# The gated residual term ga·h of the mLSTM branch: a ScalarE pre-scaled copy of hT and TensorE transposes in place of the diagonal matmuls

A Trainium2 kernel in raw Bass, reviewed for correctness before it was run.

## The reference

~~~python
import numpy as np
import jax
import jax.numpy as jnp
def _softmax(x, axis=-1):
    return jax.nn.softmax(x, axis=axis)
def _gelu(x):
    return jax.nn.gelu(x, approximate=True)
def _silu(x):
    return jax.nn.silu(x)
def _sigmoid(x):
    return jax.nn.sigmoid(x)
def _layernorm(x, axis=-1, eps=1e-05):
    m = jnp.mean(x, axis=axis, keepdims=True)
    v = jnp.var(x, axis=axis, keepdims=True)
    return (x - m) / jnp.sqrt(v + eps)
def _scatter_add(tgt, idx, src, axis=0):
    return tgt.at[idx].add(src)
def _segment_sum(src, seg, n):
    return jax.ops.segment_sum(src, seg, n)
kernel_name = 'mk_adaln_d1_jaxref_r8_9a4510'
def setup_inputs(seed: int=0):
    np.random.seed(seed)
    _w = jnp.asarray
    def _L0_attn_setup():
        import jax, jax.numpy as jnp
        import numpy as np
        D_MODEL = 128
        D_HEAD = 64
        EPS = 1e-06
        def _forward(x, norm_w, Wq, Wk, Wv, wi_w, wi_b, wf_w, wf_b, Wo, bo, Wout):
            B, T, d_model = x.shape
            d = Wq.shape[0]
            scale = 1.0 / jnp.sqrt(jnp.asarray(d, x.dtype))
            normed = x * jax.lax.rsqrt(jnp.mean(x * x, axis=-1, keepdims=True) + EPS) * norm_w
            q = jnp.einsum('btm,dm->btd', normed, Wq) * scale
            k = jnp.einsum('btm,dm->btd', normed, Wk) * scale
            v = jnp.einsum('btm,dm->btd', normed, Wv)
            zi = jnp.einsum('btm,m->bt', normed, wi_w[0]) + wi_b[0]
            zf = jnp.einsum('btm,m->bt', normed, wf_w[0]) + wf_b[0]
            o = jax.nn.sigmoid(jnp.einsum('btm,dm->btd', normed, Wo) + bo)
            qT = jnp.moveaxis(q, 1, 0)
            kT = jnp.moveaxis(k, 1, 0)
            vT = jnp.moveaxis(v, 1, 0)
            ziT = jnp.moveaxis(zi, 1, 0)
            zfT = jnp.moveaxis(zf, 1, 0)
            oT = jnp.moveaxis(o, 1, 0)
            C0 = jnp.zeros((B, d, d), x.dtype)
            n0 = jnp.zeros((B, d), x.dtype)
            m0 = jnp.full((B,), -jnp.inf, x.dtype)
            def step(carry, inp):
                C, n, m = carry
                q_t, k_t, v_t, zi_t, zf_t, o_t = inp
                m_t = jnp.maximum(zf_t + m, zi_t)
                i_p = jnp.exp(zi_t - m_t)
                f_p = jnp.exp(zf_t + m - m_t)
                C_t = f_p[:, None, None] * C + i_p[:, None, None] * (v_t[:, :, None] * k_t[:, None, :])
                n_t = f_p[:, None] * n + i_p[:, None] * k_t
                Cq = jnp.einsum('bij,bj->bi', C_t, q_t)
                denom = jnp.maximum(jnp.abs(jnp.sum(n_t * q_t, axis=-1, keepdims=True)), 1.0)
                h = o_t * Cq / denom
                return ((C_t, n_t, m_t), h)
            (C_f, n_f, m_f), hT = jax.lax.scan(step, (C0, n0, m0), (qT, kT, vT, ziT, zfT, oT))
            h = jnp.moveaxis(hT, 0, 1)
            out = x + jnp.einsum('btd,md->btm', h, Wout)
            return out
        key = jax.random.key(seed)
        ks = jax.random.split(key, 12)
        s = 0.02
        B, T = (8, 256)
        return {'x': jax.random.normal(ks[0], (B, T, D_MODEL), dtype=jnp.float32), 'norm_w': jnp.ones((D_MODEL,), dtype=jnp.float32), 'Wq': jax.random.normal(ks[1], (D_HEAD, D_MODEL), dtype=jnp.float32) * s, 'Wk': jax.random.normal(ks[2], (D_HEAD, D_MODEL), dtype=jnp.float32) * s, 'Wv': jax.random.normal(ks[3], (D_HEAD, D_MODEL), dtype=jnp.float32) * s, 'wi_w': jax.random.normal(ks[4], (1, D_MODEL), dtype=jnp.float32) * s, 'wi_b': jnp.zeros((1,), dtype=jnp.float32), 'wf_w': jax.random.normal(ks[5], (1, D_MODEL), dtype=jnp.float32) * s, 'wf_b': jnp.zeros((1,), dtype=jnp.float32), 'Wo': jax.random.normal(ks[6], (D_HEAD, D_MODEL), dtype=jnp.float32) * s, 'bo': jnp.zeros((D_HEAD,), dtype=jnp.float32), 'Wout': jax.random.normal(ks[7], (D_MODEL, D_HEAD), dtype=jnp.float32) * s}
    _L0_attn_in = _L0_attn_setup()
    def _L0_ffn_setup():
        import jax, jax.numpy as jnp
        import numpy as np
        HIDDEN = 128
        NUM_EXPERTS = 8
        TOP_K = 2
        B, S = (4, 128)
        key = jax.random.key(seed)
        ks = jax.random.split(key, 8)
        H, E = (HIDDEN, NUM_EXPERTS)
        sc = lambda fan_in: 1.0 / np.sqrt(fan_in)
        x = jax.random.normal(ks[0], (B, S, H), dtype=jnp.float32)
        Wr = jax.random.uniform(ks[1], (H, E), minval=-sc(H), maxval=sc(H), dtype=jnp.float32)
        br = jax.random.uniform(ks[2], (E,), minval=-sc(H), maxval=sc(H), dtype=jnp.float32)
        W1 = jax.random.uniform(ks[3], (E, H, 2 * H), minval=-sc(H), maxval=sc(H), dtype=jnp.float32)
        b1 = jax.random.uniform(ks[4], (E, 2 * H), minval=-sc(H), maxval=sc(H), dtype=jnp.float32)
        W2 = jax.random.uniform(ks[5], (E, 2 * H, H), minval=-sc(2 * H), maxval=sc(2 * H), dtype=jnp.float32)
        b2 = jax.random.uniform(ks[6], (E, H), minval=-sc(2 * H), maxval=sc(2 * H), dtype=jnp.float32)
        return {'x': x, 'Wr': Wr, 'br': br, 'W1': W1, 'b1': b1, 'W2': W2, 'b2': b2}
    _L0_ffn_in = _L0_ffn_setup()
    _L0_c = _w((lambda *s: np.random.randn(*s).astype(np.float32) * 0.05)(8, 128))
    _L0_wmod = _w((lambda *s: np.random.randn(*s).astype(np.float32) * 0.05)(128, 6 * 128) * 128 ** (-0.5))
    _d = {'L0_attn_x': _L0_attn_in['x'], 'L0_attn_norm_w': _L0_attn_in['norm_w'], 'L0_attn_Wq': _L0_attn_in['Wq'], 'L0_attn_Wk': _L0_attn_in['Wk'], 'L0_attn_Wv': _L0_attn_in['Wv'], 'L0_attn_wi_w': _L0_attn_in['wi_w'], 'L0_attn_wi_b': _L0_attn_in['wi_b'], 'L0_attn_wf_w': _L0_attn_in['wf_w'], 'L0_attn_wf_b': _L0_attn_in['wf_b'], 'L0_attn_Wo': _L0_attn_in['Wo'], 'L0_attn_bo': _L0_attn_in['bo'], 'L0_attn_Wout': _L0_attn_in['Wout'], 'L0_ffn_Wr': _L0_ffn_in['Wr'], 'L0_ffn_br': _L0_ffn_in['br'], 'L0_ffn_W1': _L0_ffn_in['W1'], 'L0_ffn_b1': _L0_ffn_in['b1'], 'L0_ffn_W2': _L0_ffn_in['W2'], 'L0_ffn_b2': _L0_ffn_in['b2'], 'L0_c': _L0_c, 'L0_wmod': _L0_wmod}
    _x0 = _d['L0_attn_x']
    _d['L0_attn_x'] = jax.random.normal(jax.random.fold_in(jax.random.key(seed), 1), (8, 512, 128), dtype=_x0.dtype)
    del _x0
    return _d
def reference(L0_attn_x, L0_attn_norm_w, L0_attn_Wq, L0_attn_Wk, L0_attn_Wv, L0_attn_wi_w, L0_attn_wi_b, L0_attn_wf_w, L0_attn_wf_b, L0_attn_Wo, L0_attn_bo, L0_attn_Wout, L0_ffn_Wr, L0_ffn_br, L0_ffn_W1, L0_ffn_b1, L0_ffn_W2, L0_ffn_b2, L0_c, L0_wmod):
    def _L0_attn_ref(x, norm_w, Wq, Wk, Wv, wi_w, wi_b, wf_w, wf_b, Wo, bo, Wout):
        import jax, jax.numpy as jnp
        import numpy as np
        D_MODEL = 128
        D_HEAD = 64
        EPS = 1e-06
        def _forward(x, norm_w, Wq, Wk, Wv, wi_w, wi_b, wf_w, wf_b, Wo, bo, Wout):
            B, T, d_model = x.shape
            d = Wq.shape[0]
            scale = 1.0 / jnp.sqrt(jnp.asarray(d, x.dtype))
            normed = x * jax.lax.rsqrt(jnp.mean(x * x, axis=-1, keepdims=True) + EPS) * norm_w
            q = jnp.einsum('btm,dm->btd', normed, Wq) * scale
            k = jnp.einsum('btm,dm->btd', normed, Wk) * scale
            v = jnp.einsum('btm,dm->btd', normed, Wv)
            zi = jnp.einsum('btm,m->bt', normed, wi_w[0]) + wi_b[0]
            zf = jnp.einsum('btm,m->bt', normed, wf_w[0]) + wf_b[0]
            o = jax.nn.sigmoid(jnp.einsum('btm,dm->btd', normed, Wo) + bo)
            qT = jnp.moveaxis(q, 1, 0)
            kT = jnp.moveaxis(k, 1, 0)
            vT = jnp.moveaxis(v, 1, 0)
            ziT = jnp.moveaxis(zi, 1, 0)
            zfT = jnp.moveaxis(zf, 1, 0)
            oT = jnp.moveaxis(o, 1, 0)
            C0 = jnp.zeros((B, d, d), x.dtype)
            n0 = jnp.zeros((B, d), x.dtype)
            m0 = jnp.full((B,), -jnp.inf, x.dtype)
            def step(carry, inp):
                C, n, m = carry
                q_t, k_t, v_t, zi_t, zf_t, o_t = inp
                m_t = jnp.maximum(zf_t + m, zi_t)
                i_p = jnp.exp(zi_t - m_t)
                f_p = jnp.exp(zf_t + m - m_t)
                C_t = f_p[:, None, None] * C + i_p[:, None, None] * (v_t[:, :, None] * k_t[:, None, :])
                n_t = f_p[:, None] * n + i_p[:, None] * k_t
                Cq = jnp.einsum('bij,bj->bi', C_t, q_t)
                denom = jnp.maximum(jnp.abs(jnp.sum(n_t * q_t, axis=-1, keepdims=True)), 1.0)
                h = o_t * Cq / denom
                return ((C_t, n_t, m_t), h)
            (C_f, n_f, m_f), hT = jax.lax.scan(step, (C0, n0, m0), (qT, kT, vT, ziT, zfT, oT))
            h = jnp.moveaxis(hT, 0, 1)
            out = x + jnp.einsum('btd,md->btm', h, Wout)
            return out
        return _forward(x, norm_w, Wq, Wk, Wv, wi_w, wi_b, wf_w, wf_b, Wo, bo, Wout)
    def _L0_ffn_ref(x, Wr, br, W1, b1, W2, b2):
        import jax, jax.numpy as jnp
        import numpy as np
        HIDDEN = 128
        NUM_EXPERTS = 8
        TOP_K = 2
        B, S = (4, 128)
        B_, S_, H = x.shape
        xf = x.reshape(-1, H)
        logits = xf @ Wr + br
        topk_w, topk_idx = jax.lax.top_k(logits, TOP_K)
        topk_w = jax.nn.softmax(topk_w, axis=-1)
        gate = jnp.sum(jax.nn.one_hot(topk_idx, NUM_EXPERTS, dtype=xf.dtype) * topk_w[..., None], axis=1)
        h = jax.nn.relu(jnp.einsum('th,ehf->etf', xf, W1) + b1[:, None, :])
        y = jnp.einsum('etf,efh->eth', h, W2) + b2[:, None, :]
        out = jnp.einsum('te,eth->th', gate, y)
        return out.reshape(B_, S_, H)
    x = L0_attn_x
    mod = (_silu(L0_c) @ L0_wmod).reshape(L0_c.shape[0], 6, 1, -1)
    sa, ca, ga, sb, cb, gb = (mod[:, 0], mod[:, 1], mod[:, 2], mod[:, 3], mod[:, 4], mod[:, 5])
    ga = (2 * (ga >= 0) - 1) * jnp.maximum(jnp.abs(ga), 0.25)
    gb = (2 * (gb >= 0) - 1) * jnp.maximum(jnp.abs(gb), 0.25)
    h = _layernorm(x, axis=-1) * (1 + ca) + sa
    x = x + ga * _L0_attn_ref(h, L0_attn_norm_w, L0_attn_Wq, L0_attn_Wk, L0_attn_Wv, L0_attn_wi_w, L0_attn_wi_b, L0_attn_wf_w, L0_attn_wf_b, L0_attn_Wo, L0_attn_bo, L0_attn_Wout)
    h = _layernorm(x, axis=-1) * (1 + cb) + sb
    x = x + gb * _L0_ffn_ref(h, L0_ffn_Wr, L0_ffn_br, L0_ffn_W1, L0_ffn_b1, L0_ffn_W2, L0_ffn_b2)
    return x
_drawn_inputs = setup_inputs
def setup_inputs(seed=0):
    import zlib
    import numpy as np
    out = dict(_drawn_inputs(seed))
    spreads = {'L0_attn_norm_w': (1.0, 0.6), 'L0_attn_bo': (0.0, 0.8)}
    factors = {'L0_attn_Wq': 8.0,
     'L0_attn_Wk': 8.0,
     'L0_attn_Wv': 8.0,
     'L0_attn_wi_w': 8.0,
     'L0_attn_wf_w': 8.0,
     'L0_attn_Wo': 8.0,
     'L0_attn_Wout': 8.0,
     'L0_ffn_br': 5.638,
     'L0_ffn_b1': 8.0,
     'L0_ffn_b2': 8.0}
    for name, (base, spread) in spreads.items():
        noise = np.random.default_rng([zlib.crc32(name.encode()), seed]).standard_normal(out[name].shape)
        drawn = base * np.exp(spread * noise) if base else spread * noise
        out[name] = jnp.asarray(drawn.astype(out[name].dtype))
    for name, factor in factors.items():
        out[name] = (out[name] * factor).astype(out[name].dtype)
    return out
~~~

## The kernel before

This version passed the check below.

Parts that the change does not touch are left out, as marked.

~~~python
import concourse.bass as bass
from concourse import mybir
from contextlib import ExitStack
def adaln_mlstm_moe_kernel(
    nc: bass.Bass,
    x_in: bass.AP,
    norm_w: bass.AP,
    Wq: bass.AP,
    Wk: bass.AP,
    Wv: bass.AP,
    wi_w: bass.AP,
    wi_b: bass.AP,
    wf_w: bass.AP,
    wf_b: bass.AP,
    Wo: bass.AP,
    bo: bass.AP,
    Wout: bass.AP,
    Wr: bass.AP,
    br: bass.AP,
    W1: bass.AP,
    b1: bass.AP,
    W2: bass.AP,
# ... lines 23 to 26 left out
):
# ... lines 28 to 30 left out
    ALU = mybir.AluOpType
    ACT = mybir.ActivationFunctionType
    P = 128
    B, T, D = x_in.shape
    DH = Wq.shape[0]
    E = Wr.shape[1]
    FF = W1.shape[2]
    NT = T // P
    NU = FF // P
    N = E * NU
    LAG = 3
    NMOD = wmod.shape[1] // D
    LN_EPS, RMS_EPS = 1e-5, 1e-6
    SCALE = float(DH) ** -0.5
    FAR = 1e30
    NZ = DH + 2
    NVO = NZ + DH
    NS = DH + 1
    LO = 32
    GK = LO + E
    R_C, R_B1, R_WI, R_WF, R_NORM, R_END = 0, B, B + E * NU, B + E * NU + 1, B + E * NU + 2, B + E * NU + 3
    WIDTH = [T - P * j for j in range(NT)]
    START = [sum(WIDTH[:j]) for j in range(NT)]
    NW = sum(WIDTH)
    CONSTS = 8 + E
    POOL_STEPS = (1, 8, 9, 10, 11, 12, 13, 14, 15)
    ctx = ExitStack()
    with ctx:
        def sb(name, shape, dt=fp32):
            return ctx.enter_context(nc.sbuf_tensor(name, shape, dt))
        def sem(name):
            return ctx.enter_context(nc.semaphore(name))
        ident = sb("ident", [P, P])
        ones = sb("ones", [P, P])
        tri = sb("tri", [P, P])
        far = sb("far", [P, P])
        mean_col = sb("mean_col", [P, 1])
        neg_row = sb("neg_row", [1, T])
        iota_e = sb("iota_e", [P, E])
        minus_half = sb("minus_half", [P, NT])
        sel_r = sb("sel_r", [GK, E, P], fp32r)
        small_rows = sb("small_rows", [R_END, D])
        qk_raw = sb("qk_raw", [2 * DH, D])
        vo_raw = sb("vo_raw", [2 * DH, D])
        wout_raw = sb("wout_raw", [D, DH])
        wmod_sb = sb("wmod_sb", [D, NMOD * D])
        w1_raw = sb("w1_raw", [D, E, FF])
        w2_raw = sb("w2_raw", [P, E, NU, D])
        b2_raw = sb("b2_raw", [GK, D])
        wr_sb = sb("wr_sb", [D, E])
        zb_bc = sb("zb_bc", [P, 2])
        bo_bc = sb("bo_bc", [P, DH])
        br_bc = sb("br_bc", [P, E])
        cols = sb("cols", [P, R_END])
        silu_c = sb("silu_c", [P, B])
        tanh_c = sb("tanh_c", [P, B])
        mods = sb("mods", [P, NMOD, B])
        sign_g = sb("sign_g", [P, 2, B])
        mag_g = sb("mag_g", [P, 2, B])
        wqk = sb("wqk", [D, 2 * DH])
        wvzo = sb("wvzo", [D, NVO])
        woutT = sb("woutT", [DH, D])
        diag_ga = sb("diag_ga", [P, B, D])
        wout_ga = sb("wout_ga", [DH, B, D])
        w1_hi = sb("w1_hi", [D, E, FF], fp32r)
        w1_lo = sb("w1_lo", [D, E, FF], fp32r)
        w2_hi = sb("w2_hi", [P, E, NU, D], fp32r)
        w2_lo = sb("w2_lo", [P, E, NU, D], fp32r)
        b2_hi = sb("b2_hi", [GK, D], fp32r)
        b2_lo = sb("b2_lo", [GK, D], fp32r)
        x_all = sb("x_all", [P, B * T])
        h2_hi = sb("h2_hi", [D, B * T], fp32r)
        h2_lo = sb("h2_lo", [D, B * T], fp32r)
        gateT = sb("gateT", [GK, B * T], fp32r)
        stats = [sb(f"stats{k}", [P, NT, 6]) for k in range(2)]
        mv = [sb(f"mv{k}", [P, NT, 2]) for k in range(2)]
        var_eps = [sb(f"var_eps{k}", [P, NT]) for k in range(2)]
        rstd = [sb(f"rstd{k}", [P, NT]) for k in range(2)]
        xn = [sb(f"xn{k}", [P, NT, D]) for k in range(2)]
        hT = sb("hT", [D, T])
        sq = sb("sq", [D, T])
        ms_eps = sb("ms_eps", [P, NT])
        rms = sb("rms", [P, NT])
        rms2 = sb("rms2", [P, NT])
        rms_inv = sb("rms_inv", [P, NT])
        kk = sb("kk", [2 * DH, T], fp32r)
        qq = sb("qq", [2 * DH, T], fp32r)
        qz = sb("qz", [2 * DH, T], fp32r)
        zg = sb("zg", [P, NT, 2])
        zp = sb("zp", [P, NT - 1])
        vs = sb("vs", [P, NT, NS])
        zo = sb("zo", [P, NT, DH])
        th = sb("th", [P, NT, DH])
        a_col = sb("a_col", [P, NT])
        m_row = sb("m_row", [1, T])
        mb = sb("mb", [P, NT, P])
        ew = sb("ew", [P, NW])
        den = sb("den", [P, NT])
        rden = sb("rden", [P, NT])
        uh = sb("uh", [P, NT, DH])
        hh = sb("hh", [P, NT, DH])
        hhT = sb("hhT", [DH, T])
        h2T = sb("h2T", [D, T])
        lg = sb("lg", [P, NT, E])
        mx = sb("mx", [P, NT, 8])
        ix = sb("ix", [P, NT, 8], u32)
        top_d = sb("top_d", [P, NT])
        top_e2 = sb("top_e2", [P, NT])
        top_s = sb("top_s", [P, NT])
        top_g = sb("top_g", [P, 2, NT])
        gate_a = sb("gate_a", [P, NT, E])
        gate_b = sb("gate_b", [P, NT, E])
        gates = sb("gates", [P, NT, E])
        hid = [sb(f"hid{k}", [P, T]) for k in range(4)]
        hg = [sb(f"hg{k}", [P, T]) for k in range(4)]
        hg_hi = [sb(f"hg_hi{k}", [P, T], fp32r) for k in range(4)]
        hg_lo = [sb(f"hg_lo{k}", [P, T], fp32r) for k in range(4)]
        y_sb = sb("y_sb", [D, T])
        sel = ew[0:GK, 0:E * P].rearrange("k (e m) -> k e m", e=E)
        bank = [ctx.enter_context(nc.psum_tensor(f"bank{k}", [P, 512], fp32)) for k in range(8)]
        up_bank, gate_bank, y_bank = bank[0:2], bank[2:4], bank[4]
        bA, bB, bC = bank[5], bank[6], bank[7]
        s_small = sem("s_small")
        s_wqko = sem("s_wqko")
        s_wvo = sem("s_wvo")
        s_wmod = sem("s_wmod")
        s_bc = sem("s_bc")
        s_w1 = sem("s_w1")
        s_w2 = sem("s_w2")
        s_b2 = sem("s_b2")
        s_x0 = sem("s_x0")
        s_x_row1 = sem("s_x_row1")
        s_x_rest = sem("s_x_rest")
        s_const = sem("s_const")
        s_pool = sem("s_pool")
        s_colsT = sem("s_colsT")
        s_wT = sem("s_wT")
        s_cols = sem("s_cols")
        s_tanhc = sem("s_tanhc")
        s_silu = sem("s_silu")
        s_mod = sem("s_mod")
        s_proj = sem("s_proj")
        s_dve0 = sem("s_dve0")
        s_mods = sem("s_mods")
        s_diag = sem("s_diag")
        s_gab = sem("s_gab")
        s_wga = sem("s_wga")
        s_sel0 = sem("s_sel0")
        s_sel = sem("s_sel")
        s_b2z = sem("s_b2z")
        s_b2h = sem("s_b2h")
        s_b2l = sem("s_b2l")
        s_whi = sem("s_whi")
        s_wlo = sem("s_wlo")
        s_st = [sem(f"s_st{k}") for k in range(2)]
        s_mv = [sem(f"s_mv{k}") for k in range(2)]
        s_ve = [sem(f"s_ve{k}") for k in range(2)]
        s_rs = [sem(f"s_rs{k}") for k in range(2)]
        s_xc = [sem(f"s_xc{k}") for k in range(2)]
        s_xn = [sem(f"s_xn{k}") for k in range(2)]
        s_xT = sem("s_xT")
        s_hT = sem("s_hT")
        s_sq = sem("s_sq")
        s_qk = sem("s_qk")
        s_qkT = sem("s_qkT")
        s_kqlo = sem("s_kqlo")
        s_qz = sem("s_qz")
        s_ms = sem("s_ms")
        s_mse = sem("s_mse")
        s_rms = sem("s_rms")
        s_rms2 = sem("s_rms2")
        s_vz = sem("s_vz")
        s_z = sem("s_z")
        s_zp = sem("s_zp")
        s_v = sem("s_v")
        s_zo = sem("s_zo")
        s_th = sem("s_th")
        s_F = sem("s_F")
        s_a = sem("s_a")
        s_aT = sem("s_aT")
        s_M = sem("s_M")
        s_Mb = sem("s_Mb")
        s_mask = sem("s_mask")
        s_E = sem("s_E")
        s_S = sem("s_S")
        s_P = sem("s_P")
        s_pv = sem("s_pv")
        s_den = sem("s_den")
        s_rd = sem("s_rd")
        s_hh = sem("s_hh")
        s_hhT = sem("s_hhT")
        s_hhc = sem("s_hhc")
        s_x1p = sem("s_x1p")
        s_x1 = sem("s_x1")
        s_x2T = sem("s_x2T")
        s_h2 = sem("s_h2")
        s_h2hi = sem("s_h2hi")
        s_h2lo = sem("s_h2lo")
        s_lgp = sem("s_lgp")
        s_lg = sem("s_lg")
        s_mx = sem("s_mx")
        s_ix = sem("s_ix")
        s_td = sem("s_td")
        s_te = sem("s_te")
        s_ts = sem("s_ts")
        s_g1 = sem("s_g1")
        s_g2 = sem("s_g2")
        s_gab2 = sem("s_gab2")
        s_gates = sem("s_gates")
# ... lines 240 to 260 left out
        def row(ap, b):
            return ap[:, bass.ds(b * T, T)]
        def bcast(ap, n):
            return ap.unsqueeze(2).to_broadcast([ap.shape[0], ap.shape[1], n])
# ... lines 265 to 270 left out
        def last_turns(body):
            body(B - 3, True, True, False, lambda n: True)
            body(B - 2, True, False, False, lambda n: True)
            body(B - 1, False, False, False, lambda n: n < N)
        @block.sync
        def _(sp):
# ... lines 277 to 297 left out
            with sp.Fori(0, B) as b:
                sp.wait_ge(s_o, b + 1)
                sp.dma_start(out_v[bass.ds(b, 1)].rearrange("b p j d -> p (b j) d"),
                             row(x_all, b).rearrange("p (j d) -> p j d", j=NT)).then_inc(s_out, 16)
            sp.wait_ge(s_out, 16 * B)
        @block.gpsimd
        def _(pool):
            g = nc.gpsimd
            pool.dma_start(vo_raw[0:DH, :], Wv).then_inc(s_wvo, 16)
            pool.dma_start(vo_raw[DH:2 * DH, :], Wo).then_inc(s_wvo, 16)
            g.memset(ident[:, :], 0.0).then_inc(s_pool, 1)
            g.memset(tri[:, :], 1.0).then_inc(s_pool, 1)
            g.memset(far[:, :], 0.0).then_inc(s_pool, 1)
            g.memset(minus_half[:, :], -0.5).then_inc(s_const, 1)
            g.memset(qz[0:DH, :].bitcast(fp32), 0.0).then_inc(s_const, 1)
            pool.wait_ge(s_pool, 3)
            g.affine_select(out=ident[:, :], in_=ident[:, :], compare_op=ALU.not_equal, fill=1.0, base=0,
                            pattern=[[-1, P]], channel_multiplier=1).then_inc(s_const, 1)
            g.memset(ones[:, :], 1.0).then_inc(s_const, 1)
# ... lines 317 to 324 left out
            pool.wait_ge(s_const, CONSTS)
            def norm(k, b, first=False):
                wait_apart(pool, s_mv[k], b + 1)
                g.tensor_scalar(var_eps[k][:, :], mv[k][:, :, 1], LN_EPS, None, ALU.add).then_inc(s_ve[k], 1)
# ... lines 329 to 338 left out
                m1, m2 = b + 1, b + 2
                for t in range(LAG, N + LAG):
                    if t == 7 and end:
                        norm(1, m1)
                    if t == 8 and start:
                        pool.wait_ge(s_mse, m2 + 1)
                        g.tensor_tensor(rms[:, :], ms_eps[:, :], minus_half[:, :], ALU.pow).then_inc(s_rms, 1)
                    if t == 5 and ahead:
                        norm(0, b + 3)
                    if t == 10 and end:
                        pool.wait_ge(s_h2, m1 + 1)
                        pool.wait_ge(s_h2hi, m1 + 1)
                        g.tensor_tensor(row(h2_lo, m1), h2T[:, :], row(h2_hi, m1).bitcast(fp32), ALU.subtract).then_inc(s_h2lo, 1)
                    if live(t - 1) and (t - 1) % N in POOL_STEPS:
                        k = (t - 1) % 4
                        pool.wait_ge(s_hghi, b * N + t)
                        g.tensor_tensor(hg_lo[k][:, :], hg[k][:, :], hg_hi[k][:, :].bitcast(fp32), ALU.subtract).then_inc(s_lo_pool, 1)
            norm(0, 0, first=True)
            g.memset(sel, 0.0).then_inc(s_sel0, 1)
            pool.wait_ge(s_sel0, 1)
            g.affine_select(out=sel, in_=sel, compare_op=ALU.not_equal, fill=1.0, base=0,
                            pattern=[[-1, E], [0, P]], channel_multiplier=1).then_inc(s_sel0, 1)
            pool.wait_ge(s_sel0, 2)
            g.affine_select(out=sel, in_=sel, compare_op=ALU.not_equal, fill=1.0, base=-LO,
                            pattern=[[-1, E], [0, P]], channel_multiplier=1).then_inc(s_sel0, 1)
            body(-2, False, True, True, lambda n: False)
            g.memset(gateT[:, :].bitcast(fp32), 0.0).then_inc(s_sel, 1)
            pool.wait_ge(s_whi, 1)
            g.tensor_tensor(w1_lo[:, :, :], w1_raw[:, :, :], w1_hi[:, :, :].bitcast(fp32), ALU.subtract).then_inc(s_wlo, 1)
            pool.wait_ge(s_whi, 2)
            g.tensor_tensor(w2_lo[:, :, :, :], w2_raw[:, :, :, :], w2_hi[:, :, :, :].bitcast(fp32), ALU.subtract).then_inc(s_wlo, 1)
            body(-1, True, True, True, lambda n: n >= N)
            with pool.Fori(0, B - 3) as b:
                body(b, True, True, True, lambda n: True)
            last_turns(body)
        @block.scalar
        def _(act):
            a = nc.scalar
            act.dma_start(small_rows[R_WF:R_NORM, :], wf_w).then_inc(s_small, 16)
            act.dma_start(small_rows[R_NORM:R_END, :], norm_w.rearrange("(a n) -> a n", a=1)).then_inc(s_small, 16)
            act.dma_start(qk_raw[0:DH, :], Wq).then_inc(s_wqko, 16)
            act.dma_start(qk_raw[DH:2 * DH, :], Wk).then_inc(s_wqko, 16)
            act.wait_ge(s_cols, 1)
            a.activation(tanh_c[:, :], cols[:, R_C:R_C + B], ACT.Tanh, scale=0.5).then_inc(s_tanhc, 1)
            act.wait_ge(s_mods, 1)
            def weights(p, j):
                last = a.activation(ew[:, START[j]:START[j] + P], mb[:, j, :], ACT.Exp, bias=a_col[:, j:j + 1], scale=-1.0)
                if j < NT - 1:
                    last = a.activation(ew[:, START[j] + P:START[j] + WIDTH[j]], bB[:, P * (j + 1):T],
                                        ACT.Exp, bias=a_col[:, j:j + 1], scale=-1.0)
                last.then_inc(s_E, 1)
            def body(b, end, start, ahead, live, weights_hi=False):
                m1, m2 = b + 1, b + 2
                for t in range(LAG, N + LAG):
                    if live(t):
                        n = t % N
                        act.wait_ge(s_up, b * N + (t + 1))
                        a.activation(hid[n % 4][:, :], up_bank[n % 2][:, :], ACT.Relu,
                                     bias=cols[:, R_B1 + n:R_B1 + n + 1]).then_inc(s_hid, 1)
                    if t == 10 and end:
                        a.activation(row(h2_hi, m1), bC[:, :], ACT.Identity, bias=mods[:, 3, bass.ds(m1, 1)],
                                     scale=mods[:, 4, bass.ds(m1, 1)]).then_inc(s_h2hi, 1)
                    if t == N - 1 and end:
                        act.wait_ge(s_gT, m1 + 1)
                        a.activation(row(gateT, m1)[0:E, :], gate_bank[0][0:E, :], ACT.Copy).then_inc(s_ghi, 1)
                    if t == 7 and start:
                        act.wait_ge(s_qk, m2 + 1)
                        a.activation(kk[DH:2 * DH, :], bB[DH:2 * DH, :], ACT.Copy)
                        a.activation(qq[0:DH, :], bB[0:DH, :], ACT.Copy).then_inc(s_qkT, 1)
                    if live(t - 1):
                        k = (t - 1) % 4
                        act.wait_ge(s_hg, b * N + t)
                        a.activation(hg_hi[k][:, :], hg[k][:, :], ACT.Copy).then_inc(s_hghi, 1)
                    if weights_hi and t == 7:
                        act.wait_ge(s_w1, 16)
                        a.activation(w1_hi[:, :, :], w1_raw[:, :, :], ACT.Copy).then_inc(s_whi, 1)
                        act.wait_ge(s_w2, 16)
                        a.activation(w2_hi[:, :, :, :], w2_raw[:, :, :, :], ACT.Copy).then_inc(s_whi, 1)
                    if t == 4 and end:
                        act.wait_ge(s_hhT, m1 + 1)
                        a.activation(hhT[:, :], bB[0:DH, :], ACT.Copy).then_inc(s_hhc, 1)
                    if t == 5 and start:
                        act.wait_ge(s_xT, m2 + 1)
                        a.activation(hT[:, :], bA[:, :], ACT.Identity, bias=mods[:, 0, bass.ds(m2, 1)],
                                     scale=mods[:, 1, bass.ds(m2, 1)]).then_inc(s_hT, 1)
                    if t == 6 and start:
                        a.activation(sq[:, :], bA[:, :], ACT.Square, bias=mods[:, 0, bass.ds(m2, 1)],
                                     scale=mods[:, 1, bass.ds(m2, 1)]).then_inc(s_sq, 1)
                    if t == 9 and end:
                        act.wait_ge(s_x2T, m1 + 1)
                        a.activation(h2T[:, :], bC[:, :], ACT.Identity, bias=mods[:, 3, bass.ds(m1, 1)],
                                     scale=mods[:, 4, bass.ds(m1, 1)]).then_inc(s_h2, 1)
                    if t == 10 and start:
                        act.wait_ge(s_zo, m2 + 1)
                        a.activation(th[:, :, :], zo[:, :, :], ACT.Tanh, scale=0.5).then_inc(s_th, 1)
                    if t == 12 and end:
                        act.wait_ge(s_td, m1 + 1)
                        a.activation(top_e2[:, :], top_d[:, :], ACT.Exp).then_inc(s_te, 1)
                    if start and t in (14, 15, 16):
                        if t == 14:
                            act.wait_ge(s_mask, m2 + 1)
                        if t == 16:
                            weights(m2, 3)
                        weights(m2, t - 14)
                if live(N - 1):
                    act.wait_ge(s_dn, b * N + N)
                    a.activation(y_sb[:, :], y_bank[:, :], ACT.Copy, scale=mods[:, 5, bass.ds(b, 1)]).then_inc(s_ysb, 1)
            body(-2, False, True, True, lambda n: False, weights_hi=True)
            body(-1, True, True, True, lambda n: n >= N)
            with act.Fori(0, B - 3) as b:
                body(b, True, True, True, lambda n: True)
            last_turns(body)
        @block.vector
        def _(dve):
            v = nc.vector
            def norm_stats(k, b):
                for j in range(NT):
                    last = v.bn_stats(stats[k][:, j, :], x_all[:, bass.ds(b * T + j * P, P)])
                last.then_inc(s_st[k], 1)
            def norm_aggr(k, b):
                wait_apart(dve, s_st[k], b + 1)
                for j in range(NT):
                    last = v.bn_aggr(mv[k][:, j, :], stats[k][:, j, :])
                last.then_inc(s_mv[k], 1)
            dve.wait_ge(s_colsT, 1)
            v.tensor_copy(cols[:, :], bank[0][:, 0:R_END]).then_inc(s_cols, 1)
            dve.wait_ge(s_tanhc, 1)
            v.scalar_tensor_tensor(silu_c[:, :], tanh_c[:, :], 1.0, cols[:, R_C:R_C + B], ALU.add, ALU.mult).then_inc(s_silu, 1)
            dve.wait_ge(s_x0, 16)
            norm_stats(0, 0)
            norm_aggr(0, 0)
            dve.wait_ge(s_wT, 1)
            nw = cols[:, R_NORM:R_NORM + 1]
            v.tensor_scalar(wqk[:, :], bank[1][:, 0:2 * DH], nw, SCALE, ALU.mult, ALU.mult)
# ... lines 473 to 478 left out
            for m in (3, 0):
                v.tensor_scalar(mods[:, m, :], md[:, m, :], 0.5, None, ALU.mult)
                last = v.tensor_scalar(mods[:, m + 1, :], md[:, m + 1, :], 0.5, 1.0, ALU.mult, ALU.add)
            last.then_inc(s_mods, 1)
            for n, m in enumerate((2, 5)):
                v.tensor_scalar(sign_g[:, n, :], md[:, m, :], 0.0, 1.0, ALU.is_ge, ALU.mult)
                v.tensor_scalar(mods[:, m, :], md[:, m, :], 0.5, 0.25, ALU.mult, ALU.max)
                last = v.tensor_scalar(mag_g[:, n, :], md[:, m, :], -0.5, 0.25, ALU.mult, ALU.max)
            last.then_inc(s_dve0, 1)
            dve.wait_ge(s_dve0, 1)
            v.tensor_scalar(sign_g[:, :, :], sign_g[:, :, :], 2.0, -1.0, ALU.mult, ALU.add)
            v.tensor_tensor(mag_g[:, 0, :], mag_g[:, 0, :], mods[:, 2, :], ALU.max)
            v.tensor_tensor(mag_g[:, 1, :], mag_g[:, 1, :], mods[:, 5, :], ALU.max).then_inc(s_dve0, 1)
            dve.wait_ge(s_dve0, 2)
            v.tensor_tensor(mods[:, 2, :], sign_g[:, 0, :], mag_g[:, 0, :], ALU.mult)
            v.tensor_tensor(mods[:, 5, :], sign_g[:, 1, :], mag_g[:, 1, :], ALU.mult).then_inc(s_dve0, 1)
            dve.wait_ge(s_const, CONSTS)
            def row_diag():
                dve.wait_ge(s_dve0, 3)
                v.tensor_tensor(diag_ga[:, :, :], ident[:, :].unsqueeze(1).to_broadcast([P, B, D]),
                                bcast(mods[:, 2, :], D), ALU.mult).then_inc(s_diag, 1)
            def row_weights():
                dve.wait_ge(s_gab, 2)
# ... lines 502 to 517 left out
            def scores_times_weights(m, j):
                src = (bC[:, 0:T], bA[:, 0:WIDTH[1]], bC[:, 0:WIDTH[2]], bA[:, WIDTH[1]:T])[j]
                dve.wait_ge(s_E, m * NT + (1, 2, 4, 3)[j])
                dve.wait_ge(s_S, m * NT + (1, 3, 4, 3)[j])
                w = ew[:, START[j]:START[j] + WIDTH[j]]
                v.tensor_tensor(w, w, src, ALU.mult).then_inc(s_P, 1)
            def body(b, end, start, ahead, live, first=False):
                m1, m2 = b + 1, b + 2
                def middle(t):
                    if end:
# ... lines 528 to 533 left out
                        if t == 11:
                            dve.wait_ge(s_lgp, m1 + 1)
                            v.tensor_tensor(lg[:, :, :], bC[:, 0:NT * E].rearrange("p (j e) -> p j e", j=NT),
                                            br_bc[:, :].unsqueeze(1).to_broadcast([P, NT, E]), ALU.add).then_inc(s_lg, 1)
                        if t == 12:
# ... lines 539 to 563 left out
                def after(t):
                    if end:
# ... lines 566 to 568 left out
                        if t == 5:
                            dve.wait_ge(s_x1p, m1 + 1)
                            v.tensor_tensor(row(x_all, m1), row(x_all, m1), bC[:, :], ALU.add).then_inc(s_x1, 1)
                        if t == 6:
                            norm_aggr(1, m1)
# ... lines 574 to 658 left out
                    v.scalar_tensor_tensor(den[:, :], pv[:, :, DH], -1.0, den[:, :], ALU.mult, ALU.max).then_inc(s_den, 1)
                if live(N - 1):
                    dve.wait_ge(s_yT, b + 1)
                    v.tensor_tensor(row(x_all, b), row(x_all, b), bC[:, :], ALU.add).then_inc(s_o, 1)
            F0 = 8
            pv = bA[:, 0:NT * NS].rearrange("p (j n) -> p j n", j=NT)
            vz = [k[:, 0:2 * NVO].rearrange("p (j n) -> p j n", j=2) for k in (bA, bB)]
            iota_b = iota_e[:, :].unsqueeze(1).to_broadcast([P, NT, E])
            dve.wait_ge(s_bc, 80)
            dve.wait_ge(s_x_row1, 16)
            body(-2, False, True, True, lambda n: False, first=True)
            dve.wait_ge(s_x_rest, 16)
            body(-1, True, True, True, lambda n: n >= N)
            with dve.Fori(0, B - 3) as b:
                body(b, True, True, True, lambda n: True)
            last_turns(body)
        @block.tensor
        def _(pe):
            t_ = nc.tensor
            pe.wait_ge(s_const, 3)
            pe.wait_ge(s_small, 80)
            t_.transpose(bank[0][:, 0:R_END], small_rows[:, :], ident[0:R_END, 0:R_END]).then_inc(s_colsT, 1)
            pe.wait_ge(s_wqko, 48)
            pe.wait_ge(s_wvo, 32)
            t_.transpose(bank[1][:, 0:2 * DH], qk_raw[:, :], ident[:, :])
            t_.transpose(bank[2][:, 0:2 * DH], vo_raw[:, :], ident[:, :])
            t_.transpose(bank[3][0:DH, 0:D], wout_raw[:, :], ident[:, :]).then_inc(s_wT, 1)
            pe.wait_ge(s_silu, 1)
            pe.wait_ge(s_wmod, 16)
            for m in range(NMOD):
                last = t_.matmul(bank[4][:, m * B:(m + 1) * B], wmod_sb[:, m * D:(m + 1) * D], silu_c[:, :], start=True, stop=True)
            last.then_inc(s_mod, 1)
            pe.wait_ge(s_proj, 1)
            pe.wait_ge(s_const, CONSTS)
            def row_weights(n):
                pe.wait_ge(s_diag, 1)
                t_.matmul(bank[n][:, :], ones[:, :], diag_ga[:, 4 * n:4 * n + 4, :].rearrange("p b d -> p (b d)"),
                          start=True, stop=True).then_inc(s_gab, 1)
            def scores(j, dst):
                t_.matmul(dst, kk[:, j * P:(j + 1) * P], qq[:, j * P:T], start=True, stop=False)
                t_.matmul(dst, kk[:, j * P:(j + 1) * P], qz[:, j * P:T], start=False, stop=True).then_inc(s_S, 1)
            def chain(b, end, start, t):
                m1, m2 = b + 1, b + 2
                if end:
                    if t == 4:
                        pe.wait_ge(s_rd, m1 + 1)
                        dg = diag_ga[:, :, :].rearrange("p b d -> p (b d)")[:, bass.ds(m1 * D, D)]
                        for j in range(NT):
                            t_.matmul(bC[:, j * P:(j + 1) * P], hT[:, j * P:(j + 1) * P], dg, start=j == 0, stop=False,
                                      skip_group_check=True)
                        wait_apart(pe, s_hh, m1 + 1)
                        for j in range(NT):
                            last = t_.transpose(bB[0:DH, j * P:(j + 1) * P], hh[:, j, :], ident[:, :])
                        last.then_inc(s_hhT, 1)
                    if t == 5:
                        wait_apart(pe, s_hhc, m1 + 1)
                        wg = wout_ga[:, :, :].rearrange("p b d -> p (b d)")[:, bass.ds(m1 * D, D)]
                        for j in range(NT):
                            last = t_.matmul(bC[:, j * P:(j + 1) * P], hhT[:, j * P:(j + 1) * P], wg, start=False, stop=j == NT - 1,
                                             skip_group_check=True)
                        last.then_inc(s_x1p, 1)
                if start:
                    if t == 4:
                        pe.wait_ge(s_xn[0], m2 + 1)
                        if end:
                            pe.wait_ge(s_den, m1 * 2 + 2)
                        for j in range(NT):
                            last = t_.transpose(bA[:, j * P:(j + 1) * P], xn[0][:, j, :], ident[:, :])
                        last.then_inc(s_xT, 1)
                    if t == 6:
                        pe.wait_ge(s_hT, m2 + 1)
                        t_.matmul(bB[:, :], wqk[:, :], hT[:, :], start=True, stop=True).then_inc(s_qk, 1)
                    if t == 7:
                        pe.wait_ge(s_sq, m2 + 1)
                        for j in range(NT):
                            last = t_.matmul(bA[:, j:j + 1], sq[:, j * P:(j + 1) * P], mean_col[:, :], start=True, stop=True)
                        last.then_inc(s_ms, 1)
                if end:
                    if t == 9:
                        pe.wait_ge(s_xn[1], m1 + 1)
                        for j in range(NT):
                            last = t_.transpose(bC[:, j * P:(j + 1) * P], xn[1][:, j, :], ident[:, :])
                        last.then_inc(s_x2T, 1)
                if start:
                    if t == 11:
                        pe.wait_ge(s_v, m2 + 1)
                        pe.wait_ge(s_z, m2 + 1)
                        pe.wait_ge(s_zo, m2 + 1)
                        F = bA[:, F0:F0 + NT]
                        t_.matmul(F, tri[:, :], zg[:, :, 1], start=True, stop=False, skip_group_check=True)
                        pe.wait_ge(s_zp, m2 + 1)
                        t_.matmul(F[:, 1:NT], ones[:, :], zp[:, :], start=False, stop=True, skip_group_check=True).then_inc(s_F, 1)
                    if t == 12:
                        pe.wait_ge(s_a, m2 + 1)
                        for j in range(NT):
                            last = t_.transpose(bA[0:1, j * P:(j + 1) * P], a_col[:, j:j + 1], ident[:, :])
                        last.then_inc(s_aT, 1)
                        if end:
                            pe.wait_ge(s_lg, m1 + 1)
                        pe.wait_ge(s_qz, m2 + 1)
                        scores(0, bC[:, 0:T])
                    if t == 13:
                        pe.wait_ge(s_zo, m2 + 1)
# ... lines 762 to 766 left out
                    if t == 16:
                        wait_apart(pe, s_P, m2 * NT + 1)
                        scores(2, bC[:, 0:WIDTH[2]])
                    if t == 18:
                        pe.wait_ge(s_P, m2 * NT + NT)
# ... lines 772 to 776 left out
            def keep_busy(n):
                for _ in range(n):
                    t_.matmul(bank[3][:, 0:P], ident[:, :], ones[:, :], start=True, stop=True)
            def body(b, end, start, ahead, live, first=False, opening=False):
                for t in range(LAG, N + LAG):
                    if first or opening and t < N - 1:
# ... lines 783 to 785 left out
                    if live(t):
# ... lines 787 to 797 left out
                        hx, hl, dst = row(h2_hi, own), row(h2_lo, own), up_bank[n % 2][:, :]
                        t_.matmul(dst, w_hi, hx, start=True, stop=False)
                        t_.matmul(dst, w_lo, hx, start=False, stop=False)
                        t_.matmul(dst, w_hi, hl, start=False, stop=True).then_inc(s_up, 1)
                    if t == (N - 2 if opening else N - 1) and end:
                        pe.wait_ge(s_gates, b + 2)
                        if live(N - 1):
                            wait_apart(pe, s_hg, b * N + (N - 2))
                        for k in range(NT):
                            last = t_.transpose(gate_bank[0][0:E, k * P:(k + 1) * P], gates[:, k, :], ident[:, :])
                        last.then_inc(s_gT, 1)
                    if live(t - LAG):
# ... lines 810 to 812 left out
                        pe.wait_ge(s_hghi, b * N + (n + 1))
                        t_.matmul(y_bank[:, :], w_hi, hg_hi[k][:, :], start=n == 0, stop=False)
                        t_.matmul(y_bank[:, :], w_lo, hg_hi[k][:, :], start=False, stop=False)
                        if n == 0:
                            t_.matmul(y_bank[:, :], b2_hi[:, :], row(gateT, b), start=False, stop=False)
                            t_.matmul(y_bank[:, :], b2_lo[:, :], row(gateT, b), start=False, stop=False)
                        if n in POOL_STEPS:
                            pe.wait_ge(s_lo_pool, b * los(N - 1, True) + los(n, True))
                        else:
                            pe.wait_ge(s_lo_dve, b * los(N - 1, False) + los(n, False))
                        t_.matmul(y_bank[:, :], w_hi, hg_lo[k][:, :], start=False, stop=n == N - 1).then_inc(s_dn, 1)
                    if live(t) and t % NU == 0:
                        own, e = (b, t // NU) if t < N else (b + 1, t // NU - E)
# ... lines 826 to 830 left out
                    if t == 9 and start:
                        wait_apart(pe, s_kqlo, b + 3)
                        pe.wait_ge(s_mse, b + 3)
                        for j in range(NT):
                            last = t_.matmul(vzo(j, 0, NVO), hT[:, j * P:(j + 1) * P], wvzo[:, :], start=True, stop=True)
                        last.then_inc(s_vz, 1)
                    if t == 11 and end:
                        pe.wait_ge(s_h2hi, b + 2)
                        for j in range(NT):
                            last = t_.matmul(bC[:, j * E:(j + 1) * E], h2T[:, j * P:(j + 1) * P], wr_sb[:, :], start=True, stop=True)
                        last.then_inc(s_lgp, 1)
                    chain(b, end, start, t)
                    if first and t in (8, 10):
                        row_weights((t - 8) // 2)
                if live(N - 1):
                    pe.wait_ge(s_ysb, b + 1)
                    for k in range(NT):
                        last = t_.transpose(bC[:, k * P:(k + 1) * P], y_sb[:, k * P:(k + 1) * P], ident[:, :])
                    last.then_inc(s_yT, 1)
            F0 = 8
            body(-2, False, True, True, lambda n: False, first=True)
            pe.wait_ge(s_bc, 80)
            pe.wait_ge(s_sel, 2)
# ... lines 854 to 858 left out
_INS = ["L0_attn_x", "L0_attn_norm_w", "L0_attn_Wq", "L0_attn_Wk", "L0_attn_Wv", "L0_attn_wi_w", "L0_attn_wi_b",
        "L0_attn_wf_w", "L0_attn_wf_b", "L0_attn_Wo", "L0_attn_bo", "L0_attn_Wout", "L0_ffn_Wr", "L0_ffn_br",
        "L0_ffn_W1", "L0_ffn_b1", "L0_ffn_W2", "L0_ffn_b2", "L0_c", "L0_wmod"]
def kernel(**inputs):
# ... lines 863 to 865 left out
    from concourse.bass_utils import run_bass_kernel_spmd as _run
    nc = _bacc.Bacc("TRN2", target_bir_lowering=False, num_devices=1)
    arrays, args = {}, []
    for name in _INS:
        a = _np.ascontiguousarray(inputs[name])
        arrays[f"in_{name}_dram"] = a
        args.append(nc.dram_tensor(f"in_{name}_dram", a.shape, _mybir.dt.from_np(a.dtype), kind="ExternalInput").ap())
    shape = inputs["L0_attn_x"].shape
    args.append(nc.dram_tensor("out_0_dram", shape, _mybir.dt.float32, kind="ExternalOutput").ap())
# ... lines 875 to 878 left out
~~~

## The change

The attention branch must add ga·h plus the gated output projection to x. The old code formed ga·h by multiplying each 128-column block of `hT` by a diagonal matrix of ga, in full fp32 matmuls. Here ScalarE scales `hT` by the per-partition ga into a new buffer `h_ga`, one trip ahead. TensorE then only transposes `h_ga` into bC, where the `wout_ga` matmuls add their product. This takes diagonal-matmul work off the TensorE chain and gives ScalarE one small extra activation.

~~~diff
--- before.py
+++ after.py
@@ -107,8 +107,9 @@
         var_eps = [sb(f"var_eps{k}", [P, NT]) for k in range(2)]
         rstd = [sb(f"rstd{k}", [P, NT]) for k in range(2)]
         xn = [sb(f"xn{k}", [P, NT, D]) for k in range(2)]
         hT = sb("hT", [D, T])
+        h_ga = sb("h_ga", [D, T])
         sq = sb("sq", [D, T])
         ms_eps = sb("ms_eps", [P, NT])
         rms = sb("rms", [P, NT])
         rms2 = sb("rms2", [P, NT])
@@ -190,8 +191,9 @@
         s_xn = [sem(f"s_xn{k}") for k in range(2)]
         s_xT = sem("s_xT")
         s_hT = sem("s_hT")
         s_sq = sem("s_sq")
+        s_hga = sem("s_hga")
         s_qk = sem("s_qk")
         s_qkT = sem("s_qkT")
         s_kqlo = sem("s_kqlo")
         s_qz = sem("s_qz")
@@ -380,8 +382,9 @@
             act.dma_start(qk_raw[DH:2 * DH, :], Wk).then_inc(s_wqko, 16)
             act.wait_ge(s_cols, 1)
             a.activation(tanh_c[:, :], cols[:, R_C:R_C + B], ACT.Tanh, scale=0.5).then_inc(s_tanhc, 1)
             act.wait_ge(s_mods, 1)
+            act.wait_ge(s_dve0, 3)
             def weights(p, j):
                 last = a.activation(ew[:, START[j]:START[j] + P], mb[:, j, :], ACT.Exp, bias=a_col[:, j:j + 1], scale=-1.0)
                 if j < NT - 1:
                     last = a.activation(ew[:, START[j] + P:START[j] + WIDTH[j]], bB[:, P * (j + 1):T],
@@ -423,8 +426,10 @@
                                      scale=mods[:, 1, bass.ds(m2, 1)]).then_inc(s_hT, 1)
                     if t == 6 and start:
                         a.activation(sq[:, :], bA[:, :], ACT.Square, bias=mods[:, 0, bass.ds(m2, 1)],
                                      scale=mods[:, 1, bass.ds(m2, 1)]).then_inc(s_sq, 1)
+                    if t == 8 and start:
+                        a.activation(h_ga[:, :], hT[:, :], ACT.Copy, scale=mods[:, 2, bass.ds(m2, 1)]).then_inc(s_hga, 1)
                     if t == 9 and end:
                         act.wait_ge(s_x2T, m1 + 1)
                         a.activation(h2T[:, :], bC[:, :], ACT.Identity, bias=mods[:, 3, bass.ds(m1, 1)],
                                      scale=mods[:, 4, bass.ds(m1, 1)]).then_inc(s_h2, 1)
@@ -700,13 +705,12 @@
             def chain(b, end, start, t):
                 m1, m2 = b + 1, b + 2
                 if end:
                     if t == 4:
+                        pe.wait_ge(s_hga, m1 + 1)
                         pe.wait_ge(s_rd, m1 + 1)
-                        dg = diag_ga[:, :, :].rearrange("p b d -> p (b d)")[:, bass.ds(m1 * D, D)]
                         for j in range(NT):
-                            t_.matmul(bC[:, j * P:(j + 1) * P], hT[:, j * P:(j + 1) * P], dg, start=j == 0, stop=False,
-                                      skip_group_check=True)
+                            t_.transpose(bC[:, j * P:(j + 1) * P], h_ga[:, j * P:(j + 1) * P], ident[:, :])
                         wait_apart(pe, s_hh, m1 + 1)
                         for j in range(NT):
                             last = t_.transpose(bB[0:DH, j * P:(j + 1) * P], hh[:, j, :], ident[:, :])
                         last.then_inc(s_hhT, 1)
~~~

## The check

The check is the build for the chip, then a run in the instruction-level simulator with its race detector on. The run must end, and the outputs must be finite and agree with the reference within bounds. The ways it can end:

A. it passes
B. a data race: two accesses to the same memory (SBUF, PSUM or DRAM) that nothing orders, a PSUM bank conflict among them
C. a semaphore race: a wait that different increments can meet, or an increment or clear that is not ordered with a wait and can change what the wait sees
D. deadlock or hang: instructions wait on each other for ever, whether the build finds the cycle, the simulator stops, or the run times out
E. NaN or inf turns up in an output or on the way
F. wrong values: finite, but they differ from the reference by more than the check allows
G. a read of memory that was never written or still holds another tile's data, or an access out of bounds
H. the build refuses the kernel: no space, an operand or instruction that the hardware rules do not allow, or a check of the builder such as low-precision accumulation
I. the chip stops the program with an error

## The review, before the run

**Least trusted: accumulation in bC.** The old code opened one group over the bank. The first matmul had `start=j == 0`, the other three blocks had `start=False`, and the `hhT`×`wg` matmuls followed with `start=False`. The single start cleared the bank's written bits once. Each block then set its own 128 columns, so the projection added onto all 512.

The new code writes the four blocks with `t_.transpose(bC[:, j * P:(j + 1) * P], h_ga[...], ident[:, :])`, which carries no start argument. The kernel uses bare transposes elsewhere to replace old bank contents, for example `xn[1]` into bC at t == 9. A transpose must therefore overwrite, which means it acts as its own started and stopped group.

The Trainium skill's "PSUM — Partial Sum Buffer" says that a start clears the written bits, not the data, of the whole 2 KiB bank on the quadrants written. bC is [128, 512] fp32, exactly one such bank.

Tracing the bits:
- Transpose j=0 sets columns 0–127.
- Transpose j=1 clears all 512 and sets 128–255.
- Transpose j=2 clears all and sets 256–383.
- Transpose j=3 clears all and sets 384–511.

At t == 5 the `start=False` projection matmuls find clear bits in columns 0–383 and overwrite. Only block 3 accumulates. Three of every four 128-token blocks lose ga·h, and the DVE add into `x_all` takes only the projection.

If a transpose instead left the bits untouched, they would come from earlier uses of bC such as `scores(2, bC[:, 0:WIDTH[2]])`. That covers 256 columns, so half the blocks would still be lost. `skip_group_check=True` on the projection matmuls keeps the group check from objecting.

Size of the error: |ga| ≥ 0.25 and h is a layer-normalised value of order one. About 0.25 of a unit is missing from x on 75% of tokens. The second layernorm and the top-2 routing then take the wrong x. The result is finite and far from rounding error.

**h_ga, read after write.** ACT's t == 8 increment in body(b) brings `s_hga` to b+3. PE in body(b+1) waits `pe.wait_ge(s_hga, m1 + 1)`, which is b+3. The first pair is body(-2) giving 1 and body(-1) waiting for 1. This matches on every trip, including the last turns.

**h_ga, write after read.** ACT's next write at t == 8 follows its own t == 4 `act.wait_ge(s_hhT, m1 + 1)`. PE increments that after the `h_ga` transposes. Safe.

**hT, written and read by ACT.** The t == 5 write and the t == 8 read have no direct wait. ACT waits `s_qk` at t == 7, and PE raises `s_qk` only after waiting `s_hT`, so the write has completed. The next rewrite of `hT` is ordered through `s_hga`, PE and `s_hhT`.

**mods[:, 2].** `act.wait_ge(s_dve0, 3)` covers the final product. DVE reaches 3 without needing anything later from ACT, so there is no cycle.

**bC reuse and bB.** The `s_rd` wait still precedes the first write. The `hh` transposes into bB are unchanged.

**Space.** The listed SBUF tensors come to about 204 KiB per partition. The new 2 KiB makes about 206 KiB with padding, under the roughly 208 KiB that the skill's "SBUF — State Buffer" page gives as usable. One more semaphore stays below the 256 on the core, of which some are reserved.

**Operands.** Copy with a per-partition scale is already used for `y_sb`. The transpose is fp32 in, fp32 out, 128×128, and its [token, D] orientation matches the old product. `diag_ga` still feeds `row_weights`.

Chances: A 9%, B 3%, C 1%, D 1%, E 1%, F 80%, G 2%, H 3%, I 0%.

Forecast: F

## The result

The version gave wrong values.

~~~text
output 0 (8, 512, 128): relative error 2.024e-01 (under 2e-2 is asked for); farthest at (7, 263, 23): 4.1102294921875 for 2.9116249084472656
~~~

## The repair

A later version passed the same check. Against the failing version:

~~~diff
--- before.py
+++ after.py
@@ -703,19 +703,20 @@
                 t_.matmul(dst, kk[:, j * P:(j + 1) * P], qq[:, j * P:T], start=True, stop=False)
                 t_.matmul(dst, kk[:, j * P:(j + 1) * P], qz[:, j * P:T], start=False, stop=True).then_inc(s_S, 1)
             def chain(b, end, start, t):
                 m1, m2 = b + 1, b + 2
                 if end:
                     if t == 4:
                         pe.wait_ge(s_hga, m1 + 1)
                         pe.wait_ge(s_rd, m1 + 1)
                         for j in range(NT):
-                            t_.transpose(bC[:, j * P:(j + 1) * P], h_ga[:, j * P:(j + 1) * P], ident[:, :])
+                            t_.matmul(bC[:, j * P:(j + 1) * P], h_ga[:, j * P:(j + 1) * P], ident[:, :], start=j == 0, stop=False,
+                                      is_transpose=True, skip_group_check=True)
                         wait_apart(pe, s_hh, m1 + 1)
                         for j in range(NT):
                             last = t_.transpose(bB[0:DH, j * P:(j + 1) * P], hh[:, j, :], ident[:, :])
                         last.then_inc(s_hhT, 1)
                     if t == 5:
                         wait_apart(pe, s_hhc, m1 + 1)
                         wg = wout_ga[:, :, :].rearrange("p b d -> p (b d)")[:, bass.ds(m1 * D, D)]
                         for j in range(NT):
                             last = t_.matmul(bC[:, j * P:(j + 1) * P], hhT[:, j * P:(j + 1) * P], wg, start=False, stop=j == NT - 1,
~~~

## Why

**The fault.** The new lines put four bare transposes into one bank and then ask later matmuls to add onto them:

`t_.transpose(bC[:, j * P:(j + 1) * P], h_ga[:, j * P:(j + 1) * P], ident[:, :])`

At t == 5 the projection follows with `start=False, stop=j == NT - 1`, and it must find ga·h in bC with the written bits set. The replaced matmuls carried `start=j == 0`, so the bank's bits were cleared once and the other three blocks only set their own columns.

A bare transpose passes no start flag. The passing kernel uses bare transposes to replace old contents of bC, for example for `xn[1]` at t == 9, so each evidently overwrites and is taken here to act as a started group. A start clears the bits of the whole 2 KiB bank but leaves the data. bC is 512 fp32 columns, which is exactly that bank.

After j=0 columns 0–127 are marked. The transposes for j=1, 2 and 3 each clear that and mark only their own block. When the projection runs, only columns 384–511 are marked. It adds there and overwrites columns 0–383, so ga·h is gone from three blocks. DVE then does `v.tensor_tensor(row(x_all, m1), row(x_all, m1), bC[:, :], ALU.add)` with what is left, and the second layernorm and the experts take the wrong x.

**Fit with the message.** The conditioning input is drawn so small that |ga| is clamped to 0.25. Dropping 0.25·h on 75% of the tokens gives an RMS loss near 0.25·√0.75 ≈ 0.22, against an output of order one. The reported error, whose formula is not shown, is 2.024e-01. The farthest point is token 263. If block j holds tokens 128j to 128j+127, as the causal `kk`/`qq` slices imply, that token lies in block 2, one of the lost ones. The output is finite, as the account requires.

**The repair.** It issues the same product as a matmul with `is_transpose=True`, `start=j == 0` and `stop=False`. The bank is now cleared once, at j=0. Blocks 1 to 3 find their bits clear, overwrite and mark their columns, and the projection adds onto all 512. This is a cure, because it restores the old flag sequence and the outputs agree. `skip_group_check=True`, by its name, turns off a group check; its definition is not printed. The projection already carried that argument in the failing version, where the build raised no objection.

**Not involved.** `h_ga`, `s_hga`, the ACT copy at t == 8 and the `s_dve0` wait are unchanged in the passing version.

**Not settled.** The definition of `t_.transpose` is not printed, so its start flag is inferred. One point and one overall error do not show which blocks were lost. If bare transposes left the bits as `scores(2, ...)` set them, block 2 would be lost as well. An output compared block by block would decide it (not run).

## On a chip

It would very probably do the same harm on a chip, silently. The Trainium skill's "PSUM — Partial Sum Buffer" states that a started write clears the written bits of the whole bank on its quadrants, and that a later write without start then overwrites the partial sum and raises no error. No chip run is shown, and the start flag of the bare transpose is inferred from the code.

## The review in hindsight

The review was right, in cause and letter. The deciding step was comparing the flags of the removed matmuls, `start=j == 0, stop=False`, with a transpose that carries none, and then tracing the bits through j=0 to 3 up to the `start=False` projection. It justified the unseen flag by the other bare transposes, which replace old bank contents in a kernel that had passed. Its estimate of 0.25 of a unit missing on 75% of tokens is close to the reported 2.024e-01.

Its fallback case, bits left over from `scores(2, bC[:, 0:WIDTH[2]])`, is weaker. It took that to be the last operation to set the bits of bC, while part of the t == 18 code is left out. The forecast did not depend on it.

## What to carry to other kernels

When a matmul that opens an accumulation group is replaced by a transpose helper, compare the start and stop flags of old and new, not only the product. Several started writes from one row tile to disjoint columns of one PSUM bank do not disturb each other's data while nothing accumulates. Once a later `start=False` write must add onto all of them, only the first write issued in that bank and those quadrants may start. The repair here uses fp32 transposes: on trn2 a transpose of 1- or 2-byte elements clears the bank's bits whatever its start flag, so the same edit would not cure such a kernel. An argument that skips the group check may remove an objection that could have caught this, so trace the written bits by hand wherever it appears.
